# A change to a kernel

A Trainium2 kernel in raw Bass. Each change is traced through the code before it is run; then its result is given, and at the end why.

## The inputs

The reference program's inputs, by name, type and shape:

~~~text
x: float32 [8, 512, 256]
itok_B_0_7: int32 [8]
condB_tauraws: float32 [8]
cond_256: float32 [8, 64]
condB_bn2: float32 [8]
cond_1024: float32 [8, 256]
L0_cond_weight: float32 [8, 256, 256]
L0_cond_bias: float32 [8, 256]
L0_attn_Wq: float32 [256, 256]
L0_attn_Wk: float32 [256, 256]
L0_attn_Wv: float32 [256, 256]
L0_attn_Wo: float32 [256, 256]
L0_attn_G1: float32 [256, 16]
L0_attn_G2: float32 [16, 256]
L0_attn_gamma: float32 [256]
L0_attn_beta: float32 [256]
L0_attn_theta: float32 [16, 1, 16]
L0_cond2_tau_ctx: float32 []
L0_cond2_Wg: float32 [256, 512]
L0_cond2_bg: float32 [256]
L0_cond2_Wn1: float32 [64, 256]
L0_cond2_bn1: float32 [64]
L0_cond2_Wsoma: float32 [256, 256]
L0_cond2_bsoma: float32 [256]
L0_cond2_Wtemp: float32 [256, 256]
L0_cond2_btemp: float32 [256]
L0_cond2_Wout: float32 [256, 256]
L0_cond2_gamma: float32 [256]
L0_cond2_beta: float32 [256]
L0_ffn_w_gate: float32 [1024, 256]
L0_ffn_w_up: float32 [1024, 256]
L0_ffn_w_down: float32 [256, 1024]
~~~

## The kernel

This version passes the check below.

~~~python
import concourse.bass as bass
from concourse import mybir
from contextlib import ExitStack
import numpy as np
NB, NT, CH = 8, 512, 256
NJ = 4
P = 128
MAGIC = 12582912.0
WP = {}
_off = 0
for _n, _w in (("g1", 256), ("g2", 256), ("wo", 512), ("wg", 1024), ("wn1", 256), ("wsoma", 512), ("wtemp", 512),
               ("wout", 512), ("wn2", 8), ("bg", 2), ("bsoma", 2), ("btemp", 2), ("bn1", 1), ("taurow", 1)):
    WP[_n] = (_off, _off + _w)
    _off += _w
WPN = _off
BP = {}
_off = 0
for _n, _w in (("theta", 256), ("tau", 9), ("ga", 256), ("ba", 256), ("gc", 256), ("bc", 256), ("blend", 2048)):
    BP[_n] = (_off, _off + _w)
    _off += _w
BPN = _off
CP = {}
_off = 0
for _n, _w in (("ident", 128), ("mask", 128), ("diff", 128), ("smask", 256), ("ncol", 4), ("tail", 1), ("pexp", 512)):
    CP[_n] = (_off, _off + _w)
    _off += _w
CPN = _off
class Tok:
    def __init__(self, sem, value, at=0.0):
        self.sem, self.value, self.at = sem, value, at
class Queue:
    def __init__(self, sem, strict, lag):
        self.sem, self.strict, self.lag = sem, strict, lag
        self.rate = 2.1 if lag == 0.2 else 1.0
        self.count, self.items, self.seen, self.clock = 0, [], {}, 0.0
    def wait(self, *toks):
        for t in toks:
            if t is None:
                continue
            self.clock = max(self.clock, t.at)
            if self.seen.get(t.sem, 0) < t.value:
                self.seen[t.sem] = t.value
                self.items.append(lambda e, t=t: e.wait_ge(t.sem, t.value))
    def op(self, waits, *fns):
        if self.strict and self.count:
            self.wait(Tok(self.sem, self.count))
        self.wait(*waits)
        for f, cost in fns:
            self.clock += cost * self.rate
        for f, cost in fns[:-1]:
            self.items.append(f)
        self.count += 1
        last = fns[-1][0]
        self.items.append(lambda e: last(e).then_inc(self.sem, 1))
        return Tok(self.sem, self.count, self.clock + self.lag)
    def dma(self, waits, sem, value, fn):
        self.wait(*waits)
        self.items.append(lambda e: fn(e).then_inc(sem, 16))
        return Tok(sem, value, self.clock + 3.0)
class Bank:
    def __init__(self, ap):
        self.ap, self.free = ap, []
class Ring:
    def __init__(self, banks):
        self.banks = banks
    def take(self):
        b = min((b for b in self.banks if b.free is not None), key=lambda b: max([t.at for t in b.free], default=0.0))
        w, b.free = b.free, None
        return b, w
def build(nc, x, xT, condW, ids, wpack, wqkv, bpack, cpack, ffnw, out):
    f32, bf16, i32 = mybir.dt.float32, mybir.dt.bfloat16, mybir.dt.int32
    ALU = mybir.AluOpType
    ACT = mybir.ActivationFunctionType
    AX = mybir.AxisListType.X
    ctx = ExitStack()
    with ctx:
        def sb(name, shape, dt=f32):
            return ctx.enter_context(nc.sbuf_tensor(name, shape, dt))
        def sem(name):
            return ctx.enter_context(nc.semaphore(name))
        W = sb("W", [P, WPN])
        B = sb("B", [P, BPN])
        C = sb("C", [P, CPN])
        PX = C[0:32, CP["pexp"][0]:CP["pexp"][1]].rearrange("p (j t) -> p j t", j=4)
        IDS = sb("IDS", [1, NB], i32)
        WQ = sb("WQ", [P, 2, 1024])
        CS = sb("CS", [P, NJ, 512])
        L = sb("L", [P, 8, P])
        UBL = sb("UBL", [32, CH])
        END = sb("END", [P, 8])
        LA = sb("LA", [P, 16])
        ALC = sb("ALC", [P, 1])
        ONES = sb("ONES", [P, P])
        EPS = sb("EPS", [P, 2])
        HB = sb("HB", [P, 6])
        FW = sb("FW", [P, 3, 2048], bf16)
        WS = sb("WS", [P, 8])
        X = sb("X", [P, NJ, CH])
        XT = sb("XT", [P, 2, NT])
        CW = sb("CW", [P, 514])
        YT = sb("YT", [P, 2, NT])
        TH = sb("TH", [P, 2, 512])
        TG = sb("TG", [P, 3, CH])
        V = sb("V", [P, 2, 512])
        SQK = TH
        QP = sb("QP", [P, 2, 512])
        KP = sb("KP", [P, 2, 512])
        QT = sb("QT", [P, 2, 512])
        KT = sb("KT", [P, 2, 512])
        EB = sb("EB", [P, 4, 4, P])
        SS = sb("SS", [P, 2, CH])
        OT = sb("OT", [P, 2, 2, P])
        OG = sb("OG", [P, 2, CH])
        ON = OG
        BN = sb("BN", [P, 2, 6])
        MV = sb("MV", [P, 2, 2])
        RS = sb("RS", [P, 2, 2])
        X1 = sb("X1", [P, 3, NJ, CH])
        X1T = sb("X1T", [P, 2, 2, NT])
        CT = sb("CT", [P, 2, NT])
        WGT = sb("WGT", [P, 2, NT])
        GT = WGT
        H1 = sb("H1", [65, NT])
        MT = sb("MT", [P, 32])
        MOD = sb("MOD", [P, 2, NJ, 8])
        AP_ = sb("AP_", [P, NJ, 32])
        G = sb("G", [P, 2, NJ, CH])
        UB = sb("UB", [32, 2, CH])
        GD = sb("GD", [P, 2, 4, CH])
        SC1 = GD[:, 0, :, :].rearrange("p a b -> p (a b)")
        TT = sb("TT", [P, 2, NT])
        SM = sb("SM", [P, 2, NT])
        TP = sb("TP", [P, 2, NT])
        SG = TP
        BN2 = sb("BN2", [P, 4, 6])
        MV2 = sb("MV2", [P, 4, 2])
        RS2 = sb("RS2", [P, 4, 2])
        ZN = sb("ZN", [P, 4, CH])
        ZG = ZN
        ZM = ZN
        AM = sb("AM", [P, 8, 4])
        ZQ = sb("ZQ", [P, 4, CH], bf16)
        FT = sb("FT", [P, 2, 4])
        FH = sb("FH", [P, 1024])
        FS = FH
        HP = sb("HP", [P, 2, 1024])
        STG = HP[:, :, :].rearrange("p a b -> p (a b)")
        HM = sb("HM", [P, 1024], bf16)
        IDB = sb("IDB", [P, P], bf16)
        HQ = sb("HQ", [P, 2, 1024], bf16)
        banks = [ctx.enter_context(nc.psum_tensor(f"ps{i}", [P, 512], f32)) for i in range(8)]
        ring = Ring([Bank(b) for b in banks[:6]])
        TB = Bank(banks[6])
        SB = Bank(banks[7])
        pe, act, dve, pool, sp = (Queue(sem("s_" + n), n in ("act", "dve", "pool"), lag) for n, lag in (("pe", 0.25), ("act", 0.25), ("dve", 0.15), ("pool", 0.2), ("sp", 0)))
        s_w, s_b, s_c, s_i, s_f, s_u, s_q, s_b2, s_g = (sem("d" + n) for n in "wbcifuqBg")
        s_x = [sem(f"dx{i}") for i in range(NJ)]
        s_xt, s_cw = sem("dxt"), sem("dcw")
        s_o = [sem(f"do{i}") for i in range(12)]
        T = {}
        def got(*k):
            return T.get(k)
        def w_(n):
            return W[:, WP[n][0]:WP[n][1]]
        def b_(n):
            return B[:, BP[n][0]:BP[n][1]]
        def c_(n):
            return C[:, CP[n][0]:CP[n][1]]
        def size(a):
            n = 1
            for v in a.shape[1:]:
                n *= v
            return n
        def mm(o, l, r, start=True, stop=True):
            return (lambda e: e.matmul(o, l, r, start=start, stop=stop, skip_group_check=True),
                    size(r) * 0.42e-3 if r.dtype == bf16 else max(size(r) * 0.84e-3, size(l) * 1.1e-3))
        def tr(o, i):
            return lambda e: e.transpose(o, i, c_("ident")), 0.11
        def trb(o, i):
            return lambda e: e.transpose(o, i, IDB[:, :]), 0.06
        def half(bk):
            return bk.ap[:, :].bitcast(bf16)
        def af(o, i, f, bias=0.0, scale=1.0):
            return lambda e: e.activation(o, i, f, bias=bias, scale=scale), 0.1 + size(o) * 0.84e-3
        def el(o, fn):
            return fn, 0.08 + size(o) * 1.05e-3
        def tt(o, a, b, op):
            return el(o, lambda e: e.tensor_tensor(o, a, b, op))
        def ts(o, a, s1, op0, s2=None, op1=None):
            if op1 is None:
                return el(o, lambda e: e.tensor_scalar(o, a, s1, None, op0))
            return el(o, lambda e: e.tensor_scalar(o, a, s1, s2, op0, op1))
        def stt(o, a, s, b, op0, op1):
            return el(o, lambda e: e.scalar_tensor_tensor(o, a, s, b, op0, op1))
        def cp(o, a):
            return el(o, lambda e: e.tensor_copy(o, a))
        def rec(o, a):
            return el(o, lambda e: e.reciprocal(o, a))
        def red_(o, a, op, absolute=False):
            return el(a, lambda e: e.tensor_reduce(o, a, AX, op, apply_absolute_value=absolute))
        def ms(o, v):
            return el(o, lambda e: e.memset(o, v))
        def bst(o, a):
            return el(a, lambda e: e.bn_stats(o, a))
        def bag(o, a):
            return el(o, lambda e: e.bn_aggr(o, a))
        ident, mask = c_("ident"), c_("mask")
        t_i = sp.dma([], s_i, 16, lambda e: e.dma_start(IDS[:, :], ids))
        t_c = act.dma([], s_c, 16, lambda e: e.dma_start(C[:, :], cpack))
        t_b = act.dma([], s_b, 16, lambda e: e.dma_start(B[:, 0:BP["blend"][0]], bpack[0:BP["blend"][0]].partition_broadcast(P)))
        def load(b):
            v = 16 * (b + 1)
            def cw(e):
                r = e.value_load(IDS[0:1, b:b + 1], min_val=0, max_val=NB - 1)
                return e.dma_start(CW[:, :], condW[bass.ds(r, 1), :, :].rearrange("a p n -> (a p) n"))
            T["cw", b] = sp.dma([t_i, got("y", b - 1)], s_cw, v, cw)
            T["xt", b] = sp.dma([got("y", b - 1)], s_xt, v, lambda e: e.dma_start(XT[:, :, :], xT[b]))
        def load_x(b, j):
            T["x", b, j] = sp.dma([got("x1", 4 * (b - 1) + j)], s_x[j], 16 * (b + 1),
                                  lambda e: e.dma_start(X[:, j, :], x[b, :, j, :]))
        load(0)
        t_g = sp.dma([], s_g, 16, lambda e: e.dma_start(W[:, 0:512], wpack[:, 0:512]))
        t_wq = sp.dma([], s_q, 16, lambda e: e.dma_start(WQ[:, :, 0:768], wqkv))
        t_w = sp.dma([], s_w, 16, lambda e: e.dma_start(W[:, 512:], wpack[:, 512:]))
        for j in range(NJ):
            load_x(0, j)
        t_b2 = sp.dma([], s_b2, 16, lambda e: e.dma_start(B[:, BP["blend"][0]:], bpack[BP["blend"][0]:].partition_broadcast(P)))
        t_idb = dve.op([t_c], cp(IDB[:, :], c_("ident")))
        t_one = dve.op([], ms(ONES[:, :], 1.0))
        t_ap0 = dve.op([], ms(AP_[:, :, :], 0.0))
        t_v0 = dve.op([], ms(V[:, :, :], 0.0))
        t_h1 = dve.op([], ms(H1[64:65, :], 1.0))
        dve.op([], ms(EPS[:, 0:1], 4e-5))
        t_eps = dve.op([], ms(EPS[:, 1:2], -0.5))
        bk, fr = ring.take()
        g1, g2 = w_("g1")[0:16, :], w_("g2")[0:16, :]
        t1 = pe.op([t_g] + fr, *[mm(bk.ap[:, k * 256:(k + 1) * 256], g1[:, k * P:(k + 1) * P], g2) for k in range(2)])
        t_wg = act.op([t1], af(WQ[:, :, 768:1024], bk.ap[:, :].rearrange("p (k n) -> p k n", k=2), ACT.Copy))
        bk.free = [t_wg]
        TWO_PI = 6.283185307179586
        c1, c2 = 6.28125, 0.0019350051879882812
        c3 = TWO_PI - c1 - c2
        def rotation(j0, j1):
            n = (j1 - j0) * 256
            ang, red, rnd = STG[:, 0:n], STG[:, 1024:1024 + n], SC1[:, 0:n]
            t = None
            for j in range(j0, j1):
                t = dve.op([t_b, t_c, T.get(("cs", 0))], ts(ang[:, (j - j0) * 256:(j - j0 + 1) * 256], b_("theta"), c_("ncol")[:, j:j + 1], ALU.mult))
            t_s = T.get(("cs", 0))
            for cs, off in ((0, 0.25), (1, 0.0)):
                t = dve.op([t, t_s], ts(rnd, ang, 1.0 / TWO_PI, ALU.mult, off, ALU.add))
                t = dve.op([t], ts(rnd, rnd, MAGIC, ALU.add, MAGIC, ALU.subtract))
                t = dve.op([t], stt(red, rnd, -c1, ang, ALU.mult, ALU.add))
                t = dve.op([t], stt(red, rnd, -c2, red, ALU.mult, ALU.add))
                t = dve.op([t], stt(red, rnd, -c3, red, ALU.mult, ALU.add))
                t = dve.op([t], ts(red, red, off * TWO_PI, ALU.add, 3.1415925, ALU.min))
                t = dve.op([t], ts(red, red, -3.1415925, ALU.max))
                dst = CS[:, j0:j1, :].rearrange("p j (h c d) -> p j h c d", h=16, c=2)[:, :, :, cs, :]
                t_s = act.op([t], af(dst, red.rearrange("p (j h d) -> p j h d", j=j1 - j0, h=16), ACT.Sin))
            t = dve.op([t_s], ts(CS[:, j0:j1, :], CS[:, j0:j1, :], 0.5, ALU.mult))
            for j in range(j0, j1):
                T["cs", j] = t
        rotation(0, 1)
        t_half = dve.op([t_w], ts(HB[:, :], W[:, WP["bg"][0]:WP["bg"][0] + 6], 0.5, ALU.mult))
        bl = b_("blend").rearrange("p (d c) -> p d c", d=8)
        blc = b_("blend").rearrange("p (d c) -> p c d", d=8)
        def stream_tables():
            yield [("sqk", 0)]
            rotation(1, 4)
            yield [("rq", 0)]
            t0 = dve.op([], ms(LA[:, :], 0.0))
            t0 = dve.op([t_b], cp(LA[:, 0:9], b_("tau")))
            t0 = dve.op([t_w, t0], cp(LA[:, 9:10], w_("taurow")))
            p1, p2 = SC1[:, 0:16], SC1[:, 16:32]
            t1 = dve.op([t0, T["cs", 3]], stt(p1, LA[:, :], -1.0, LA[:, :], ALU.mult, ALU.max))
            t1 = act.op([t1], af(p2, p1, ACT.Exp, scale=-1.0))
            t1 = act.op([t1], af(p1, p2, ACT.Ln, bias=1.0))
            t1 = dve.op([t1], stt(LA[:, :], LA[:, :], 0.0, p1, ALU.max, ALU.add))
            t_la = dve.op([t1], ts(LA[:, :], LA[:, :], -1.0, ALU.mult))
            mx = STG[:, 0:256]
            t2 = dve.op([t_b2, T["cs", 3]], red_(mx, blc, ALU.max))
            t2 = dve.op([t2], tt(bl, bl, mx.unsqueeze(1).to_broadcast([P, 8, CH]), ALU.subtract))
            T["alc"] = act.op([t_la], af(ALC[:, :], LA[:, 8:9], ACT.Exp))
            for d in range(8):
                t1 = act.op([t_la, t_c], af(L[:, d, :], c_("diff"), ACT.Exp, scale=LA[:, d:d + 1]))
            T["end"] = act.op([t_la], af(END[:, :], LA[:, 0:8], ACT.Exp, scale=c_("tail")))
            T["px"] = act.op([t_la], af(PX[:, :, :], c_("pexp")[0:32, :].rearrange("p (j t) -> p j t", j=4), ACT.Exp,
                                        scale=LA[0:32, 9:10]))
            t2 = act.op([t2], af(bl, bl, ACT.Exp))
            T["L"] = dve.op([t1], tt(L[:, :, :], L[:, :, :], mask.unsqueeze(1).to_broadcast([P, 8, P]), ALU.mult))
            yield [("em", 1)]
            t2 = dve.op([t2], red_(mx, blc, ALU.add))
            t2 = dve.op([t2], rec(mx, mx))
            yield [("em", 2)]
            T["bl"] = dve.op([t2], tt(bl, bl, mx.unsqueeze(1).to_broadcast([P, 8, CH]), ALU.mult))
            T["ubl"] = None
            for j in range(NJ):
                T["ubl"] = act.dma([T["bl"]], s_u, 64,
                                   lambda e, j=j: e.dma_start(UBL[8 * j:8 * j + 8, :], B[0:1, BP["blend"][0]:BP["blend"][1]]
                                                              .rearrange("p (d c) -> p d c", d=8)))
        def ffn_weights():
            s = STG
            for n in range(3):
                yield ["bl"] if n == 0 else [("fw", n - 1)]
                td = sp.dma([T["bl"] if n == 0 else T["fw", n - 1]], s_f, 16 * (n + 1), lambda e, n=n: e.dma_start(s[:, :], ffnw[n]))
                T["wld", n] = td
                yield [("wld", n)]
                T["wsum", n] = dve.op([td], red_(WS[:, n:n + 1], s[:, :], ALU.add, True))
                yield [("wsum", n)]
                bk, fr = ring.take()
                t = pe.op([T["wsum", n], t_one] + fr, mm(bk.ap[:, 0:1], ONES[:, :], WS[:, n:n + 1]))
                T["ws", n] = t = dve.op([t], ts(WS[:, n:n + 1], bk.ap[:, 0:1], 1.0 / 262144, ALU.mult, 1e-5, ALU.max))
                bk.free = [t]
                t = dve.op([t], rec(WS[:, 3 + n:4 + n], WS[:, n:n + 1]))
                T["wq1", n] = t = dve.op([t], ts(s[:, :], s[:, :], WS[:, 3 + n:4 + n], ALU.mult, MAGIC, ALU.add))
                yield [("wq1", n)]
                T["wq2", n] = t = dve.op([t], ts(s[:, :], s[:, :], MAGIC + 1, ALU.min, MAGIC - 1, ALU.max))
                yield [("wq2", n)]
                T["fw", n] = dve.op([t], ts(FW[:, n, :], s[:, :], MAGIC, ALU.subtract))
            yield [("fw", 2)]
            t = dve.op([T["ws", 0], T["ws", 1]], stt(WS[:, 6:7], WS[:, 0:1], 0.5, WS[:, 1:2], ALU.mult, ALU.mult))
            T["ws", 3] = dve.op([T["ws", 0]], ts(WS[:, 7:8], WS[:, 0:1], 0.5, ALU.mult))
            T["ws", 4] = t
        NC = NB * NJ
        def N(*keys):
            return [k for k in keys if all(not isinstance(v, int) or v >= 0 for v in k[1:2])]
        def G_(*keys):
            return [T[k] for k in N(*keys)]
        def vheads(s):
            v = V[:, s, :]
            return bass.AP(v.tensor, v.offset, [list(v.ap[0]), [64, 8], [48, 2], [1, 16]])
        def vgroup(s, g):
            v = V[:, s, 128 * g:128 * g + 1]
            return bass.AP(v.tensor, v.offset, [list(v.ap[0]), [64, 2], [48, 2], [1, 16]])
        def stream_a():
            for b in range(NB):
                for o in range(2):
                    yield [("cw", b), ("xt", b)] + N(("proj", 4 * b - 1))
                    bk, fr = ring.take()
                    t = pe.op([T["cw", b], T["xt", b]] + fr,
                              *[mm(bk.ap[:, :], CW[:, h * 256 + o * P:h * 256 + (o + 1) * P], XT[:, h, :], h == 0, h == 1)
                                for h in range(2)])
                    ty = act.op([t] + G_(("proj", 4 * b - 1)), af(YT[:, o, :], bk.ap[:, :], ACT.Identity, bias=CW[:, 512 + o:513 + o]))
                    bk.free = [ty]
                T["y", b] = ty
                if b + 1 < NB:
                    load(b + 1)
                for j in range(NJ):
                    c = 4 * b + j
                    s, s3 = c % 2, c % 3
                    cols = slice(j * P, (j + 1) * P)
                    yield [("y", b)] + N(("rk", c - 2), ("rq", c - 2), ("og", c - 3), ("o", c - 2))
                    b1, f1 = ring.take()
                    b2, f2 = ring.take()
                    tp = pe.op([ty, t_wq, t_wg] + f1 + f2,
                               *[mm(bk.ap[:, :], YT[:, h, cols], WQ[:, h, n * 512:(n + 1) * 512], h == 0, h == 1)
                                 for n, bk in ((0, b1), (1, b2)) for h in range(2)])
                    T["proj", c] = tp
                    t1 = act.op([tp] + G_(("rk", c - 2), ("rq", c - 2)), af(TH[:, s, :], b1.ap[:, :], ACT.Tanh, scale=0.5))
                    T["tg", c] = act.op(G_(("og", c - 3)), af(TG[:, s3, :], b2.ap[:, 256:512], ACT.Tanh, scale=0.5))
                    T["v", c] = act.op([t_v0] + G_(("o", c - 2)), af(vheads(s), b2.ap[:, 0:256].rearrange("p (a w e) -> p a w e", a=8, w=2), ACT.Copy))
                    b2.free = [T["v", c]]
                    T["sqk", c] = tq = dve.op([t1], stt(SQK[:, s, :], TH[:, s, :], 1.0, b1.ap[:, :], ALU.add, ALU.mult))
                    b1.free = [tq]
                    yield [("sqk", c), ("cs", j)] + N(("qT", c - 2), ("smm", c - 2), ("kT", c - 2))
                    def rope(eng, dst, col, waits):
                        v = SQK[:, s, col:col + 256].rearrange("p (h d) -> p h d", h=16)
                        return eng.op(waits, tt(dst[:, s, :].rearrange("p (h c d) -> p h c d", h=16, c=2),
                                                v.unsqueeze(2).to_broadcast([P, 16, 2, 16]),
                                                CS[:, j, :].rearrange("p (h c d) -> p h c d", h=16, c=2), ALU.mult))
                    T["rk", c] = rope(pool, KP, 256, [tq, T["cs", j]] + G_(("kT", c - 2), ("smm", c - 2)))
                    T["rq", c] = rope(dve, QP, 0, [tq, T["cs", j]] + G_(("qT", c - 2)))
                    for nm, src, dst, rr in (("q", QP, QT, "rq"), ("k", KP, KT, "rk")):
                        yield [(rr, c)] + N(("e", c - 2), ("o", c - 2))
                        bk, fr = ring.take()
                        t = pe.op([T[rr, c], t_c] + fr, *[tr(bk.ap[:, g * P:(g + 1) * P], src[:, s, g * P:(g + 1) * P]) for g in range(4)])
                        T[nm + "T", c] = act.op([t] + G_(("e", c - 2), ("o", c - 2)), af(dst[:, s, :], bk.ap[:, :], ACT.Copy))
                        bk.free = [T[nm + "T", c]]
        def stream_b():
            for c in range(NC):
                j, s, s3 = c % 4, c % 2, c % 3
                yield [("qT", c), ("kT", c), ("v", c)] + N(("o", c - 1))
                eb = [ring.take() for _ in range(4)]
                te = pe.op([T["qT", c], T["kT", c]] + [w for _, fr in eb for w in fr],
                           *[mm(eb[i][0].ap[:, g * P:(g + 1) * P], KT[32 * i:32 * i + 32, s, g * P:(g + 1) * P],
                                QT[32 * i:32 * i + 32, s, g * P:(g + 1) * P]) for g in range(4) for i in range(4)])
                T["e", c] = te
                if j < NJ - 1:
                    t = pe.op([T["rk", c], T["v", c]] + G_(("ss", c - 1)),
                              *[mm(SB.ap[:, g * 64:(g + 1) * 64], KP[:, s, g * P:(g + 1) * P], vgroup(s, g),
                                   j == 0 and g == 0, g == 3) for g in range(4)])
                    T["smm", c] = t
                for i in range(4):
                    tm = dve.op([te] + G_(("o", c - 1)),
                                tt(EB[:, i, :, :], eb[i][0].ap[:, :].rearrange("p (g n) -> p g n", g=4),
                                   mask.unsqueeze(1).to_broadcast([P, 4, P]), ALU.mult))
                    eb[i][0].free = [tm]
                if j < NJ - 1:
                    T["ss", c] = dve.op([t] + G_(("o", c - 1)), tt(SS[:, s, :], SB.ap[:, 0:256], c_("smask"), ALU.mult))
                else:
                    T["ss", c] = T["ss", c - 1]
                T["em", c] = tm
                yield [("em", c)] + N(("wo", c - 2))
                bk, fr = ring.take()
                fns = []
                if j > 0:
                    fns += [mm(bk.ap[64 * (g % 2):64 * (g % 2) + 64, (g // 2) * P:(g // 2 + 1) * P],
                               SS[:, 1 - s, g * 64:(g + 1) * 64], QT[:, s, g * P:(g + 1) * P], g < 2, False) for g in range(4)]
                for w in range(2):
                    for p in range(8):
                        h = 2 * p + w
                        fns.append(mm(bk.ap[32 * (p % 4):32 * (p % 4) + 32, (p // 4) * P:(p // 4 + 1) * P],
                                      V[:, s, 64 * p + 32 * w:64 * p + 32 * w + 32], EB[:, h % 4, h // 4, :],
                                      j == 0 and w == 0 and p < 4, w == 1))
                to = pe.op([tm, T["v", c], T["qT", c]] + (G_(("ss", c - 1)) if j else []) + fr, *fns)
                T["o", c] = to
                if j == NJ - 1:
                    T["smm", c] = to
                T["ot", c] = act.op([to] + G_(("wo", c - 2)), af(OT[:, s, :, :], bk.ap[:, 0:256].rearrange("p (k n) -> p k n", k=2), ACT.Copy))
                bk.free = [T["ot", c]]
        def stream_c():
            wo = w_("wo").rearrange("p (k n) -> p k n", k=2)
            for c in range(NC):
                b, j, s = c // 4, c % 4, c % 2
                cols = slice(j * P, (j + 1) * P)
                yield [("o", c), ("x", b, j)]
                T["xb", c] = pool.op([T["x", b, j], t_b], tt(X[:, j, :], X[:, j, :], b_("ba"), ALU.add))
                yield [("ot", c), ("tg", c)] + N(("x1", c - 2))
                bk, fr = ring.take()
                T["wo", c] = t = pe.op([T["ot", c], t_w] + fr, *[mm(bk.ap[:, 0:256], OT[:, s, h, :], wo[:, h, :], h == 0, h == 1) for h in range(2)])
                T["og", c] = t = dve.op([t, T["tg", c]] + G_(("x1", c - 2)), stt(OG[:, s, :], TG[:, c % 3, :], 1.0, bk.ap[:, 0:256], ALU.add, ALU.mult))
                bk.free = [t]
                t = dve.op([t], bst(BN[:, s, :], OG[:, s, :]))
                t = dve.op([t] + G_(("on", c - 2)), bag(MV[:, s, :], BN[:, s, :]))
                t = pool.op([t, t_eps] + G_(("on", c - 2)), ts(RS[:, s, 0:1], MV[:, s, 1:2], EPS[:, 0:1], ALU.add))
                T["rs", c] = pool.op([t], tt(RS[:, s, 1:2], RS[:, s, 0:1], EPS[:, 1:2], ALU.pow))
                yield [("rs", c)] + N(("st", c - 12))
                T["on", c] = t = dve.op([T["rs", c]], ts(ON[:, s, :], OG[:, s, :], MV[:, s, 0:1], ALU.subtract, RS[:, s, 1:2], ALU.mult))
                t = pool.op([t, t_b], tt(ON[:, s, :], ON[:, s, :], b_("ga"), ALU.mult))
                T["x1", c] = t = pool.op([t, T["xb", c]] + G_(("st", c - 12)), tt(X1[:, b % 3, j, :], ON[:, s, :], X[:, j, :], ALU.add))
                if b + 1 < NB:
                    load_x(b + 1, j)
                yield [("x1", c)] + N(("gt", b - 2, 1), ("soma", b - 2, 1))
                bk, fr = ring.take()
                t = pe.op([t] + fr, *[tr(bk.ap[:, g * P:(g + 1) * P], X1[:, b % 3, j, g * P:(g + 1) * P]) for g in range(2)])
                T["x1t", c] = act.op([t] + G_(("gt", b - 2, 1), ("soma", b - 2, 1)),
                                     af(X1T[:, b % 2, :, cols], bk.ap[:, 0:256].rearrange("p (k n) -> p k n", k=2), ACT.Copy))
                bk.free = [T["x1t", c]]
        def stream_d():
            wn1 = w_("wn1").rearrange("p (k n) -> p k n", k=2)
            wg = w_("wg").rearrange("p (k n) -> p k n", k=4)
            wsoma = w_("wsoma").rearrange("p (k n) -> p k n", k=2)
            for b in range(NB):
                k = b % 2
                yield [("x1t", 4 * b + 3), "alc", "end"] + N(("wg", b - 1, 1), ("mod", b - 1))
                tx = T["x1t", 4 * b + 3]
                bk, fr = ring.take()
                t = pe.op([tx, t_w] + fr, *[mm(bk.ap[:, :], wn1[:, h, :], X1T[:, k, h, :], h == 0, h == 1) for h in range(2)])
                T["h1", b] = act.op([t, t_h1] + G_(("mod", b - 1)), af(H1[0:64, :], bk.ap[0:64, :], ACT.Gelu, bias=w_("bn1")[0:64, :]))
                bk.free = [T["h1", b]]
                for h in range(2):
                    T["ctx", b] = dve.op([tx, T["alc"]] + G_(("wg", b - 1, 1)), el(CT[:, h, :], lambda e, h=h, k=k: e.tensor_tensor_scan(
                        CT[:, h, :], ALC[:, 0:1].to_broadcast([P, NT]), X1T[:, k, h, :], 0.0, ALU.mult, ALU.add)))
                yield [("h1", b)] + N(("modv", b - 1), ("gd", 4 * (b - 2) + 3), ("u", b - 1))
                bk, fr = ring.take()
                T["mod", b] = t = pe.op([T["h1", b]] + fr, *[mm(bk.ap[:, j * 8:(j + 1) * 8], H1[0:65, j * P:(j + 1) * P], w_("wn2")[0:65, :]) for j in range(4)])
                t = act.op([t] + G_(("modv", b - 1)), af(MT[:, :], bk.ap[:, 0:32], ACT.Tanh, scale=0.5))
                bk.free = [t]
                T["modv", b] = tmod = dve.op([t] + G_(("gd", 4 * (b - 2) + 3), ("apd", b - 1)),
                                             ts(MOD[:, k, :, :], MT[:, :].rearrange("p (j d) -> p j d", j=4), 0.25, ALU.mult, 0.5, ALU.add))
                for j in range(NJ):
                    T["apd", b] = dve.op([tmod, T["end"], t_ap0] + G_(("u", b - 1)), tt(AP_[:, j, 8 * j:8 * j + 8], MOD[:, k, j, :], END[:, :], ALU.mult))
                for o in range(2):
                    yield [("ctx", b)] + N(("gtr", 4 * (b - 1) + 3))
                    bk, fr = ring.take()
                    T["wg", b, o] = t = pe.op([tx, T["ctx", b]] + fr,
                                              *[mm(bk.ap[:, :], wg[:, h, o * P:(o + 1) * P],
                                                   X1T[:, k, h, :] if h < 2 else CT[:, h - 2, :], h == 0, h == 3) for h in range(4)])
                    t = act.op([t, t_half] + G_(("gtr", 4 * (b - 1) + 3)), af(WGT[:, o, :], bk.ap[:, :], ACT.Tanh, bias=HB[:, o:o + 1], scale=0.5))
                    bk.free = [t]
                    T["gt", b, o] = dve.op([t], stt(GT[:, o, :], WGT[:, o, :], 1.0, X1T[:, k, o, :], ALU.add, ALU.mult))
                for o in range(2):
                    yield N(("sg", b - 1, 1))
                    bk, fr = ring.take()
                    T["soma", b, o] = t = pe.op([tx] + fr, *[mm(bk.ap[:, :], wsoma[:, h, o * P:(o + 1) * P], X1T[:, k, h, :], h == 0, h == 1) for h in range(2)])
                    T["sm", b, o] = act.op([t] + G_(("sg", b - 1, 1)), af(SM[:, o, :], bk.ap[:, :], ACT.Gelu, bias=w_("bsoma")[:, o:o + 1]))
                    bk.free = [T["sm", b, o]]
                for j in range(NJ):
                    yield [("gt", b, 1)] + N(("gd", 4 * (b - 2) + j), ("u", b - 2))
                    bk, fr = ring.take()
                    T["gtr", 4 * b + j] = t = pe.op([T["gt", b, 1]] + fr, *[tr(bk.ap[:, o * P:(o + 1) * P], GT[:, o, j * P:(j + 1) * P]) for o in range(2)])
                    T["g", 4 * b + j] = act.op([t] + G_(("gd", 4 * (b - 2) + j), ("u", b - 2)), af(G[:, k, j, :], bk.ap[:, 0:256], ACT.Copy))
                    bk.free = [T["g", 4 * b + j]]
                yield [("g", 4 * b + 3), ("apd", b), "ubl"] + N(("tmp", 4 * (b - 2) + 3))
                bk, fr = ring.take()
                T["u", b] = t = pe.op([T["apd", b]] + [T["g", 4 * b + j] for j in range(4)] + fr,
                                      *[mm(bk.ap[0:32, 0:256], AP_[:, j, :], G[:, k, j, :], j == 0, j == 3) for j in range(4)])
                T["ub", b] = dve.op([t, T["ubl"]] + G_(("tmp", 4 * (b - 2) + 3)), tt(UB[:, k, :], bk.ap[0:32, 0:256], UBL[:, :], ALU.mult))
                bk.free = [T["ub", b]]
        def stream_e():
            for c in range(NC):
                b, j = c // 4, c % 4
                k = b % 2
                bk = TB
                for q in range(2):
                    if q == 0:
                        yield [("g", c), ("modv", b), "bl"] + N(("tmpq", c - 1, q))
                    else:
                        yield N(("tmpq", c - 1, q), ("temp", b - 1, 1))
                    for d in range(4):
                        t = dve.op([T["g", c], T["modv", b], T["bl"]] + G_(("tmpq", c - 1, q)),
                                   stt(GD[:, q, d, :], bl[:, 4 * q + d, :], MOD[:, k, j, 4 * q + d:4 * q + d + 1], G[:, k, j, :], ALU.mult, ALU.mult))
                    T["gd", c] = T["gdq", c, q] = t
                    yield [("gdq", c, q)] + ([("ub", b)] if q else [])
                    fns = []
                    for o in range(2):
                        oc = slice(o * P, (o + 1) * P)
                        for d in range(4):
                            fns.append(mm(bk.ap[:, oc], GD[:, q, d, oc], L[:, 4 * q + d, :], q == 0 and o == 0 and d == 0, False))
                        if j and q:
                            fns.append(mm(bk.ap[:, oc], UB[0:8 * j, k, oc], PX[0:8 * j, j, :], False, False))
                    T["tmpq", c, q] = pe.op([T["gd", c], T["L"], T["px"]] + ([T["ub", b]] if q else bk.free), *fns)
                T["tmp", c] = T["tmpq", c, 1]
                T["tt", c] = act.op([T["tmp", c]] + G_(("temp", b - 1, 1)),
                                    af(TT[:, :, j * P:(j + 1) * P], bk.ap[:, 0:256].rearrange("p (k n) -> p k n", k=2), ACT.Copy))
                bk.free = [T["tt", c]]
        def stream_f():
            wtemp = w_("wtemp").rearrange("p (k n) -> p k n", k=2)
            wout = w_("wout").rearrange("p (k n) -> p k n", k=2)
            for b in range(NB):
                for o in range(2):
                    yield [("tt", 4 * b + 3), ("sm", b, o)] + N(("wout", 4 * (b - 1) + 3))
                    bk, fr = ring.take()
                    T["temp", b, o] = t = pe.op([T["tt", 4 * b + 3]] + fr, *[mm(bk.ap[:, :], wtemp[:, h, o * P:(o + 1) * P], TT[:, h, :], h == 0, h == 1) for h in range(2)])
                    t = act.op([t, t_half] + G_(("wout", 4 * (b - 1) + 3)), af(TP[:, o, :], bk.ap[:, :], ACT.Tanh, bias=HB[:, 4 + o:5 + o], scale=0.5))
                    bk.free = [t]
                    T["sg", b, o] = dve.op([t, T["sm", b, o]], stt(SG[:, o, :], TP[:, o, :], 1.0, SM[:, o, :], ALU.add, ALU.mult))
                for j in range(NJ):
                    c = 4 * b + j
                    s = c % 4
                    yield [("sg", b, 1)] + N(("ztr", c - 4))
                    bk, fr = ring.take()
                    T["wout", c] = t = pe.op([T["sg", b, 1]] + fr, *[mm(bk.ap[:, 0:256], SG[:, h, j * P:(j + 1) * P], wout[:, h, :], h == 0, h == 1) for h in range(2)])
                    T["zc", c] = act.op([t] + G_(("ztr", c - 4)), af(ZN[:, s, :], bk.ap[:, 0:256], ACT.Copy))
                    bk.free = [T["zc", c]]
                    t = dve.op([T["zc", c]], bst(BN2[:, s, :], ZN[:, s, :]))
                    t = dve.op([t] + G_(("zn", c - 4)), bag(MV2[:, s, :], BN2[:, s, :]))
                    t = pool.op([t, t_eps] + G_(("zn", c - 4)), ts(RS2[:, s, 0:1], MV2[:, s, 1:2], EPS[:, 0:1], ALU.add))
                    T["rs2", c] = pool.op([t], tt(RS2[:, s, 1:2], RS2[:, s, 0:1], EPS[:, 1:2], ALU.pow))
        def stream_g():
            for c in range(NC):
                s, a = c % 4, c % 8
                yield [("rs2", c), ("zc", c)] + N(("fin", c - 8))
                T["zn", c] = t = dve.op([T["zc", c], T["rs2", c]], ts(ZN[:, s, :], ZN[:, s, :], MV2[:, s, 0:1], ALU.subtract, RS2[:, s, 1:2], ALU.mult))
                t = dve.op([t], tt(ZG[:, s, :], ZN[:, s, :], b_("gc"), ALU.mult))
                t = dve.op([t], tt(ZG[:, s, :], ZG[:, s, :], b_("bc"), ALU.add))
                t = dve.op([t] + G_(("fin", c - 8)), red_(AM[:, a, 0:1], ZG[:, s, :], ALU.max, True))
                t = dve.op([t], ts(AM[:, a, 1:2], AM[:, a, 0:1], 1e-5, ALU.max, 1.0 / 127, ALU.mult))
                t = dve.op([t], rec(AM[:, a, 2:3], AM[:, a, 1:2]))
                T["zm", c] = t = dve.op([t], ts(ZM[:, s, :], ZG[:, s, :], AM[:, a, 2:3], ALU.mult, MAGIC, ALU.add))
        def stream_g2():
            for c in range(NC):
                s = c % 4
                yield [("zm", c)] + N(("gu", c - 4))
                bk, fr = ring.take()
                T["ztr", c] = t = pe.op([T["zm", c]] + fr, *[tr(bk.ap[:, g * P:(g + 1) * P], ZM[:, s, g * P:(g + 1) * P]) for g in range(2)])
                T["zq", c] = act.op([t] + G_(("gu", c - 4)), af(ZQ[:, c % 4, :], bk.ap[:, 0:256], ACT.Copy, bias=-MAGIC))
                bk.free = [T["zq", c]]
        def stream_h():
            wgt = FW[:, 0, :].rearrange("p (k n) -> p k n", k=2)
            wup = FW[:, 1, :].rearrange("p (k n) -> p k n", k=2)
            for c in range(NC):
                s, a = c % 2, c % 8
                for n in range(2):
                    nc_ = slice(n * 512, (n + 1) * 512)
                    yield [("zq", c), ("ws", 3), ("fw", 2)] + N(("fin", c - 2), ("hm", c - 2), ("hp", c - 1, n))
                    if n == 0:
                        tf0 = dve.op([T["zm", c], T["ws", 3]] + G_(("fin", c - 2)), tt(FT[:, s, 0:1], AM[:, a, 1:2], WS[:, 7:8], ALU.mult))
                        tf = dve.op([], stt(AM[:, a, 3:4], AM[:, a, 1:2], AM[:, a, 1:2], WS[:, 6:7], ALU.mult, ALU.mult))
                    b1, f1 = ring.take()
                    b2, f2 = ring.take()
                    t = pe.op([T["zq", c], T["fw", 0], T["fw", 1]] + f1 + f2,
                              *[mm(bk.ap[:, :], ZQ[:, c % 4, h * P:(h + 1) * P], w[:, h, nc_], h == 0, h == 1)
                                for bk, w in ((b1, wgt), (b2, wup)) for h in range(2)])
                    T["gu", c] = t
                    t = act.op([t, tf0] + G_(("hp", c - 1, n)), af(FH[:, nc_], b1.ap[:, :], ACT.Tanh, scale=FT[:, s, 0:1]))
                    t = dve.op([t], stt(FS[:, nc_], FH[:, nc_], 1.0, b1.ap[:, :], ALU.add, ALU.mult))
                    b1.free = [t]
                    T["hp", c, n] = t = dve.op([t, T["fw", 2]] + G_(("hm", c - 2)), tt(HP[:, s, nc_], FS[:, nc_], b2.ap[:, :], ALU.mult))
                    b2.free = [t]
                yield [("hp", c, 1)] + N(("htr", c - 1))
                t = dve.op([t], red_(FT[:, s, 1:2], HP[:, s, :], ALU.max, True))
                t = dve.op([t, tf], ts(FT[:, s, 1:2], FT[:, s, 1:2], AM[:, a, 3:4], ALU.mult, 1e-5, ALU.max))
                t = dve.op([t], rec(FT[:, s, 2:3], FT[:, s, 1:2]))
                t = dve.op([t], ts(FT[:, s, 2:3], FT[:, s, 2:3], AM[:, a, 3:4], ALU.mult, 127.0, ALU.mult))
                T["fq", c] = dve.op([T["ws", 2], t], ts(FT[:, s, 3:4], FT[:, s, 1:2], WS[:, 2:3], ALU.mult, 1.0 / 127, ALU.mult))
                t = pool.op([t], ts(HP[:, s, :], HP[:, s, :], FT[:, s, 2:3], ALU.mult, MAGIC, ALU.add))
                T["hm", c] = pool.op([t] + G_(("htr", c - 1)), ts(HM[:, :], HP[:, s, :], -MAGIC, ALU.add, 1.0, ALU.mult))
        def stream_i():
            wdn = FW[:, 2, :].rearrange("p (k n) -> p k n", k=8)
            for c in range(NC):
                b, j, s = c // 4, c % 4, c % 2
                yield [("hm", c)] + N(("dn", c - 2))
                for n in range(2):
                    bk, fr = ring.take()
                    T["htr", c] = t2 = pe.op([T["hm", c]] + fr, *[trb(half(bk)[:, g * P:(g + 1) * P], HM[:, n * 512 + g * P:n * 512 + (g + 1) * P]) for g in range(4)])
                    T["hq", c] = th = act.op([t2] + G_(("dn", c - 2)), af(HQ[:, s, n * 512:(n + 1) * 512], half(bk)[:, 0:512], ACT.Copy))
                    bk.free = [th]
                yield [("hq", c)]
                bk, fr = ring.take()
                T["dn", c] = t = pe.op([T["hq", c], T["fw", 2]] + fr, *[mm(bk.ap[:, 0:256], HQ[:, s, i * P:(i + 1) * P], wdn[:, i, :], i == 0, i == 7) for i in range(8)])
                T["fin", c] = t = dve.op([t, T["fq", c]] + [T["x1t", c]], stt(X1[:, b % 3, j, :], bk.ap[:, 0:256], FT[:, s, 3:4], X1[:, b % 3, j, :], ALU.mult, ALU.add))
                bk.free = [t]
                T["st", c] = sp.dma([t], s_o[c % 12], 16 * (c // 12 + 1), lambda e, b=b, j=j: e.dma_start(out[b, j], X1[:, b % 3, j, :]))
        def stream_w():
            yield from ffn_weights()
        streams = [[g(), None] for g in (stream_i, stream_h, stream_g2, stream_g, stream_f, stream_e, stream_d, stream_c, stream_b, stream_a, stream_w, stream_tables)]
        for g in streams:
            g[1] = next(g[0])
        while streams:
            best = None
            for n, g in enumerate(streams):
                if g[1] is not None and any(k not in T for k in g[1]):
                    continue
                ready = max([T[k].at for k in g[1] or []], default=0.0)
                start = max(ready, pe.clock)
                cost = (start, n)
                if best is None or cost < best[0]:
                    best = (cost, g)
            assert best is not None, [g[1] for g in streams]
            g = best[1]
            try:
                g[1] = next(g[0])
            except StopIteration:
                streams.remove(g)
        sp.wait(*[T["st", c] for c in range(20, 32)])
        act.wait(Tok(s_u, 64))
        block = ctx.enter_context(nc.Block())
        @block.sync
        def _(e):
            for f in sp.items:
                f(e)
        @block.gpsimd
        def _(e):
            for f in pool.items:
                f(e)
        @block.vector
        def _(e):
            for f in dve.items:
                f(e)
        @block.scalar
        def _(e):
            for f in act.items:
                f(e)
        @block.tensor
        def _(e):
            for f in pe.items:
                f(e)
def _cols(a, k):
    a = np.asarray(a)
    return np.ascontiguousarray(a.reshape(k, P, -1).transpose(1, 0, 2).reshape(P, -1))
def _pad(a):
    a = np.asarray(a)
    o = np.zeros((P, a.shape[1]), a.dtype)
    o[:a.shape[0]] = a
    return o
def _wide(a):
    o = np.zeros((a.shape[0], P), a.dtype)
    o[:, :a.shape[1]] = a
    return o
def _constants():
    p, f = np.arange(P)[:, None], np.arange(P)[None, :]
    pe = np.zeros((P, NJ, P), np.float32)
    for r in range(32):
        for J in range(NJ):
            pe[r, J] = np.maximum(128 * (J - r // 8 - 1) + np.arange(P) + 1, 0)
    parts = {
        "ident": np.eye(P), "mask": (f >= p) * 1.0, "diff": np.maximum(f - p, 0),
        "smask": (p // 32 == (np.arange(256)[None, :] % 64) // 16) * 1.0,
        "ncol": p + 128 * np.arange(4)[None, :], "tail": 127 - p, "pexp": pe.reshape(P, 512),
    }
    return np.concatenate([np.asarray(parts[n], np.float32) for n in CP], axis=1)
def kernel(**inputs):
    import concourse.bacc as _bacc
    from concourse import mybir as _mybir
    from concourse.bass_utils import run_bass_kernel_spmd as _run
    a = {n: np.asarray(v) for n, v in inputs.items()}
    x = a["x"]
    cwt = a["L0_cond_weight"].transpose(0, 2, 1).reshape(8, 2, P, 256).transpose(0, 2, 1, 3).reshape(8, P, 512)
    cwb = a["L0_cond_bias"].reshape(8, 2, P).transpose(0, 2, 1)
    wp = {
        "wo": _cols(a["L0_attn_Wo"], 2), "wg": _cols(a["L0_cond2_Wg"].T, 4), "wn1": _cols(_wide(a["L0_cond2_Wn1"].T), 2),
        "wsoma": _cols(a["L0_cond2_Wsoma"].T, 2), "wtemp": _cols(a["L0_cond2_Wtemp"].T, 2),
        "wout": _cols(a["L0_cond2_Wout"].T, 2), "g1": _pad(a["L0_attn_G1"].T), "g2": _pad(a["L0_attn_G2"]),
        "wn2": _pad(np.concatenate([a["cond_256"].T, a["condB_bn2"][None, :]], axis=0)),
        "bg": _cols(a["L0_cond2_bg"][:, None], 2), "bsoma": _cols(a["L0_cond2_bsoma"][:, None], 2),
        "btemp": _cols(a["L0_cond2_btemp"][:, None], 2), "bn1": _pad(a["L0_cond2_bn1"][:, None]),
        "taurow": _pad(np.tile(a["condB_tauraws"], 4)[:, None]),
    }
    bp = {"theta": a["L0_attn_theta"], "tau": np.concatenate([a["condB_tauraws"], a["L0_cond2_tau_ctx"].reshape(1)]),
          "ga": a["L0_attn_gamma"], "ba": a["L0_attn_beta"], "gc": a["L0_cond2_gamma"], "bc": a["L0_cond2_beta"],
          "blend": a["cond_1024"]}
    arrays = {
        "x": x.reshape(8, 4, P, 256).transpose(0, 2, 1, 3),
        "xT": x.transpose(0, 2, 1).reshape(8, 2, P, 512).transpose(0, 2, 1, 3),
        "condW": np.concatenate([cwt, cwb], axis=2),
        "ids": a["itok_B_0_7"].reshape(1, 8),
        "wpack": np.concatenate([wp[n] for n in WP], axis=1),
        "wqkv": np.concatenate([a["L0_attn_Wq"], a["L0_attn_Wk"], a["L0_attn_Wv"]], axis=1).reshape(2, P, 768).transpose(1, 0, 2),
        "bpack": np.concatenate([bp[n].reshape(-1) for n in BP]),
        "cpack": _constants(),
        "ffnw": np.stack([_cols(a["L0_ffn_w_gate"].T, 2), _cols(a["L0_ffn_w_up"].T, 2), _cols(a["L0_ffn_w_down"].T, 8)]),
    }
    arrays = {n: np.ascontiguousarray(v) for n, v in arrays.items()}
    nc = _bacc.Bacc("TRN2", target_bir_lowering=False, num_devices=1)
    args = [nc.dram_tensor(n, v.shape, _mybir.dt.from_np(v.dtype), kind="ExternalInput").ap() for n, v in arrays.items()]
    o = nc.dram_tensor("out", (8, 4, P, 256), _mybir.dt.float32, kind="ExternalOutput").ap()
    build(nc, *args, o)
    r = _run(nc, [arrays], core_ids=[0])
    return np.asarray(r.results[0]["out"]).reshape(8, 512, 256)
~~~

## The check

Each version is built for the chip and then run in the instruction-level simulator with its race detector on. The run must end, and the outputs must be finite and agree with the reference within bounds. A version can fail by a data race, a semaphore race, a deadlock, NaN or inf, wrong values, a read of memory that it has not written, or a refusal by the build. The simulator fills memory that was never written with NaN and refuses most reads of bytes that still belong to an earlier tile.

## Change 1, to the kernel above

~~~diff
--- before.py
+++ after.py
@@ -510,7 +510,9 @@
                     for d in range(4):
                         t = dve.op([T["g", c], T["modv", b], T["bl"]] + G_(("tmpq", c - 1, q)),
                                    stt(GD[:, q, d, :], bl[:, 4 * q + d, :], MOD[:, k, j, 4 * q + d:4 * q + d + 1], G[:, k, j, :], ALU.mult, ALU.mult))
-                    T["gd", c] = T["gdq", c, q] = t
+                    T["gdq", c, q] = t
+                    if q == 1:
+                        T["gd", c] = t
                     yield [("gdq", c, q)] + ([("ub", b)] if q else [])
                     fns = []
                     for o in range(2):
@@ -519,7 +521,7 @@
                             fns.append(mm(bk.ap[:, oc], GD[:, q, d, oc], L[:, 4 * q + d, :], q == 0 and o == 0 and d == 0, False))
                         if j and q:
                             fns.append(mm(bk.ap[:, oc], UB[0:8 * j, k, oc], PX[0:8 * j, j, :], False, False))
-                    T["tmpq", c, q] = pe.op([T["gd", c], T["L"], T["px"]] + ([T["ub", b]] if q else bk.free), *fns)
+                    T["tmpq", c, q] = pe.op([T["gdq", c, q], T["L"], T["px"]] + ([T["ub", b]] if q else bk.free), *fns)
                 T["tmp", c] = T["tmpq", c, 1]
                 T["tt", c] = act.op([T["tmp", c]] + G_(("temp", b - 1, 1)),
                                     af(TT[:, :, j * P:(j + 1) * P], bk.ap[:, 0:256].rearrange("p (k n) -> p k n", k=2), ACT.Copy))
@@ -582,7 +584,8 @@
                     t = pe.op([T["zq", c], T["fw", 0], T["fw", 1]] + f1 + f2,
                               *[mm(bk.ap[:, :], ZQ[:, c % 4, h * P:(h + 1) * P], w[:, h, nc_], h == 0, h == 1)
                                 for bk, w in ((b1, wgt), (b2, wup)) for h in range(2)])
-                    T["gu", c] = t
+                    if n == 1:
+                        T["gu", c] = t
                     t = act.op([t, tf0] + G_(("hp", c - 1, n)), af(FH[:, nc_], b1.ap[:, :], ACT.Tanh, scale=FT[:, s, 0:1]))
                     t = dve.op([t], stt(FS[:, nc_], FH[:, nc_], 1.0, b1.ap[:, :], ALU.add, ALU.mult))
                     b1.free = [t]
~~~

### Trace

1. The diff, hunk by hunk.
 - stream_e, first hunk: `T["gdq", c, q] = t` is still set for both halves. `T["gd", c]` is set only when `q == 1`. This concerns the release of GD, G and MOD; no shape changes.
 - stream_e, second hunk: the temporal matmul waits on `T["gdq", c, q]` instead of `T["gd", c]`. The bank is TB.
 - stream_h: `T["gu", c] = t` is set only when `n == 1`. This concerns the ZQ slot `c % 4`.
 - No buffer, semaphore, shape or index is added.

2. Does the matmul at q=0 look up a missing key? With c=0, q=0, `T["gd", 0]` does not exist yet, but the changed line reads `T["gdq", 0, 0]`, assigned just above the yield `[("gdq", c, q)]`. With q=1 it reads `T["gdq", 0, 1]`. In the former code `T["gd", c]` held the same Tok at the same moment, since both names were bound to `t` and only stream_e writes them. The emitted wait therefore has the same semaphore s_dve and the same count. The four `stt` ops of a half precede that count, and the strict DVE queue waits on its own previous count before each op, so the last token covers all four.

3. Who else reads "gd"? All readers are in stream_d. The MOD step yields `("gd", 4 * (b - 2) + 3)` before its `G_`. The G step yields `("gd", 4 * (b - 2) + j)` before its `G_`. Hence no `T[k]` lookup meets an absent key. For b=0 and b=1 the index is negative and `N` drops it. For b=2, j=0 the key is ("gd", 0), now bound to the token of q=1; for b=7, j=3 it is ("gd", 23).

4. Is the later token enough for G and MOD? The q=1 half of chunk c reads `G[:, k, j, :]` and MOD columns 4..7. A writer for b+2 uses the same k, and its wait now covers both halves. G also waits on ("u", b-2), the other reader of G, so every reader is covered. MOD's other reader, apd of the same k, is covered by `("apd", b - 1)` on the ordered DVE queue. This closes on those lists.

5. Who reads "gu"? Only stream_g2: `N(("gu", c - 4))` in the yield, then the ACT write to `ZQ[:, c % 4, :]`. For c=4 it now needs the n=1 matmul of chunk 0; for c=31 that of chunk 27. The n=1 group of 4 matmuls is the last reader of that slot. The Trainium skill's TensorE page says matmuls start and complete in program order, so the n=1 token also covers n=0.

6. Can the build-time scheduler run dry (`assert best is not None`)? For gd: stream_d at batch b waits for chunk 4(b-2)+3, q=1. Stream_e needs g, modv and ub of batch b-2, finished before stream_d reached b, plus ("temp", b-3, 1). Stream_f can supply that from tt and sm of batch b-3 and earlier wout tokens. For gu: h on chunk c-4, n=1 needs zq(c-4), fin(c-6), hm(c-6), hp(c-5,1), none of which needs zq(c). No cycle. Chunk 31 closes likewise.

7. Can the chip deadlock? Each wait uses a Tok created by an operation already emitted, so the emission order is itself a valid order for all queues. No wait points forward.

8. Does the changed availability reorder the schedule and expose an unguarded access? The only candidates removed are stream_d or stream_g2 steps chosen between the first and second half of the chunk they wait for. Had the former version made such a choice, MOD, G or ZQ would have been overwritten before the second half was emitted, giving wrong values. Since that version passes, those choices were not taken. Removing candidates that never won `cost < best[0]` leaves every choice the same, so queue contents and bank choices from Ring stay the same.

9. Bank safety of TB: q=0 still waits `bk.free`, and q=1 still follows on PE with `T["ub", b]`. `start` remains true only for q=0, o=0, d=0, so the accumulation group is untouched.

10. Forecast: no fault found. The riskiest access is the q=0 temporal matmul reading `GD[:, 0]`, closed by `T["gdq", c, q]`, which names the same count as before. The other two edits only delay publication until the last reader exists. A pass is expected.

Verdict before the run: it passes the check (chance of passing: 97 in 100).

### Result

The version passed the check.

## Why change 1 passed

A near version failed with a data race:

~~~text
RaceCondition: Single-core race (core 0)
WRITE(ZQ) without proper synchronization with prior op READ(ZQ) which is PE instruction #1272, but this WRITE is only synchronized with PE instructions through #1255.
Prior Instruction I-7828 :  PE Matmult out=[dt.float32@ps2_set:[[512, 128], [1, 512]]] in=[dt.bfloat16@FW_set+2560:[[6144, 128], [1, 512]], dt.bfloat16@ZQ_set+768:[[1024, 128], [1, 128]]] start_tensor_calc=True stop_tensor_calc=False tile_size=(128, 128) tile_position=(0, 0) 
[cut]
~~~

From that version to this one:

~~~diff
--- before.py
+++ after.py
@@ -511,5 +511,7 @@
                         t = dve.op([T["g", c], T["modv", b], T["bl"]] + G_(("tmpq", c - 1, q)),
                                    stt(GD[:, q, d, :], bl[:, 4 * q + d, :], MOD[:, k, j, 4 * q + d:4 * q + d + 1], G[:, k, j, :], ALU.mult, ALU.mult))
-                    T["gd", c] = T["gdq", c, q] = t
+                    T["gdq", c, q] = t
+                    if q == 1:
+                        T["gd", c] = t
                     yield [("gdq", c, q)] + ([("ub", b)] if q else [])
                     fns = []
@@ -520,5 +522,5 @@
                         if j and q:
                             fns.append(mm(bk.ap[:, oc], UB[0:8 * j, k, oc], PX[0:8 * j, j, :], False, False))
-                    T["tmpq", c, q] = pe.op([T["gd", c], T["L"], T["px"]] + ([T["ub", b]] if q else bk.free), *fns)
+                    T["tmpq", c, q] = pe.op([T["gdq", c, q], T["L"], T["px"]] + ([T["ub", b]] if q else bk.free), *fns)
                 T["tmp", c] = T["tmpq", c, 1]
                 T["tt", c] = act.op([T["tmp", c]] + G_(("temp", b - 1, 1)),
@@ -583,5 +585,6 @@
                               *[mm(bk.ap[:, :], ZQ[:, c % 4, h * P:(h + 1) * P], w[:, h, nc_], h == 0, h == 1)
                                 for bk, w in ((b1, wgt), (b2, wup)) for h in range(2)])
-                    T["gu", c] = t
+                    if n == 1:
+                        T["gu", c] = t
                     t = act.op([t, tf0] + G_(("hp", c - 1, n)), af(FH[:, nc_], b1.ap[:, :], ACT.Tanh, scale=FT[:, s, 0:1]))
                     t = dve.op([t], stt(FS[:, nc_], FH[:, nc_], 1.0, b1.ap[:, :], ALU.add, ALU.mult))
@@ -625,5 +628,5 @@
                 ready = max([T[k].at for k in g[1] or []], default=0.0)
                 start = max(ready, pe.clock)
-                cost = (max(start, pe.clock + 1.0), -n)
+                cost = (start, n)
                 if best is None or cost < best[0]:
                     best = (cost, g)
~~~

The most exposed place is `ZQ[:, c % 4, :]`. In `stream_h` two groups of matmuls read it, `n == 0` and `n == 1`, with a yield between them. `stream_g2` refills the slot from ACT once `("gu", c - 4)` exists, and besides the strict ACT queue's wait on its own previous count, the ACT write waits only for that token and for the new chunk's own transposes, `[t] + G_(("gu", c - 4))`. With `if n == 1:` the key appears only after the last reading group is emitted, so no schedule can refill early. The Trainium skill's TensorE page says matmuls complete in program order, so that token also covers `n == 0`.

The near version set `T["gu", c] = t` on both passes. Its message shows the unprotected read: `FW_set+2560` is 2048 + 512, the `wup` columns of `n == 1` at `h == 0`, and `ZQ_set+768` is slot 3. The write was synchronized only through #1255, short of #1272. This fits waits on the `n == 0` token and on transposes that `stream_g2` emitted before the `n == 1` group.

Its `cost` used `max(start, pe.clock + 1.0)` and `-n`. That makes steps startable within the next 1.0 tie and lets `stream_g2`, later in the list than `stream_h`, win them. The kernel before the change also published early; its order `(start, n)` protected it by choosing no harmful step between the passes. The guard without the changed `cost` line was not run on the near version.

On a chip. No chip run of this version is shown, and a pass in the simulator leaves that open.

The trace in hindsight. Step 5 decided it: the `n=1` group is the last reader of the ZQ slot, and the refill now waits for it. Step 8 saw the same gap and correctly credited the earlier order of choices for the previous kernel's safety.

One part of step 8 is false: ZQ overwritten early, "giving wrong values". The near run shows a data race for ZQ, since the ACT write and the later PE read lack an ordering. Step 1 says `T["gd", c]` concerns "the release of GD"; GD is released by `("tmpq", c - 1, q)`, while `gd` releases G and MOD.

The pass settles the doubt of step 6 about an empty choice in the builder. Recounted and right: chunk key 23 for b=7, j=3, and four matmuls in the group.

To carry over. When a token for freeing a buffer is set inside a loop whose body yields to a scheduler, check that it is published only after the last reader is emitted; otherwise a change to the scheduling cost can turn a gap that no order used into a race.
